# A change to a kernel

A Trainium2 kernel in Tile for eight cores. Each change is traced through the code before it is run; then its result is given, and at the end why.

## The inputs

From the reference program:

~~~python
kernel_name = 'mk_decoder_postln_d1_seqx_r8_51a411'
~~~

The reference program's inputs, by name, type and shape, before any split over the cores:

~~~text
x: bfloat16 [4, 256, 256]
ctx_512: bfloat16 [4, 256, 64]
L0_attn_Wq: bfloat16 [256, 256]
L0_attn_Wk: bfloat16 [256, 64]
L0_attn_Wv: bfloat16 [256, 64]
L0_attn_Wo: bfloat16 [256, 256]
L0_xattn_W0: bfloat16 [8, 64, 32]
L0_xattn_a_self0: bfloat16 [8, 32]
L0_xattn_a_neigh0: bfloat16 [8, 32]
L0_xattn_b0: bfloat16 [8, 32]
L0_xattn_W1: bfloat16 [8, 256, 32]
L0_xattn_a_self1: bfloat16 [8, 32]
L0_xattn_a_neigh1: bfloat16 [8, 32]
L0_xattn_b1: bfloat16 [8, 32]
L0_ffn_gate_w: bfloat16 [256, 8]
L0_ffn_gate_b: bfloat16 [8]
L0_ffn_w1: bfloat16 [8, 256, 1024]
L0_ffn_b1: bfloat16 [8, 1024]
L0_ffn_w2: bfloat16 [8, 1024, 256]
L0_ffn_b2: bfloat16 [8, 256]
~~~

## The kernel

This version passes the check below. Parts that the changes do not touch are left out, as marked.

~~~python
import numpy as np
import concourse.bass as bass
from concourse import mybir
from concourse.kernels.custom_comms.operand import DstId, remote_transfer
from concourse.libnrt import PhysicalAddress, get_dma_mask_from_physical, logical_to_physical_core_id
BF = mybir.dt.bfloat16
F32 = mybir.dt.float32
F32R = mybir.dt.float32r
U32 = mybir.dt.uint32
I32 = mybir.dt.int32
ACT = mybir.ActivationFunctionType
ALU = mybir.AluOpType
AX = mybir.AxisListType
ENG = mybir.EngineType
G8 = [list(range(8))]
ISQ = float(1.0 / np.sqrt(np.float32(8.0)))
# ... lines 17 to 21 left out
def _tables():
# ... lines 23 to 27 left out
    ck, sk = cos.T[pair], sin.T[pair] * sign[:, None]
    rope = np.concatenate([ck, sk], 1)
    row = np.arange(128)
    maskj = (((row % 32) // 8)[:, None] == np.arange(4)[None, :]).astype(np.float32)
    iota = np.broadcast_to(np.arange(8, dtype=np.float32)[None], (128, 8))
    heads = ((row // 8)[:, None] == (row // 8)[None, :]).astype(np.float32)
    misc = np.concatenate([maskj, iota, heads], 1)
    causal, bias = [], []
    for r in range(2):
        causal.append((row[:, None] <= (2 * np.arange(64) + r)[None, :]).astype(np.float32))
        bias.append(np.where(np.arange(256)[None, :] <= (2 * row + r)[:, None], 0.0, -1.0e30).astype(np.float32))
    sel = np.zeros((8, 8, 128), np.float32)
    for h in range(8):
        sel[h, h] = 1.0
    c = np.ascontiguousarray
    return c(rope), c(misc), c(np.stack(causal)), c(np.stack(bias)), sel.reshape(8, 1024)
def _route(arm, rank, sender=None):
    def phys_of(r):
        return logical_to_physical_core_id(arm.logical - arm.logical % 8 + r, arm.node_id_4, trn_type="TRN2")
    phys = phys_of(rank)
    mask = get_dma_mask_from_physical(arm.pa.phys if sender is None else phys_of(sender), phys)
    pa = PhysicalAddress.from_phys(phys)
    return DstId(rid=pa.rid, pnc=pa.pnc), [e for e in range(16) if mask >> e & 1]
def _mask(engines):
    return sum(1 << e for e in engines)
def kernel(tc, ins, outs):
    nc = tc.nc
    out = outs[0]
    rope_np, misc_np, causal_np, bias_np, sel_np = _tables()
    rope_t = nc.inline_tensor(rope_np, name="tab_rope")
    misc_t = nc.inline_tensor(misc_np, name="tab_misc")
    causal_t = nc.inline_tensor(causal_np, name="tab_causal")
    bias_t = nc.inline_tensor(bias_np, name="tab_bias")
    sel_t = nc.inline_tensor(sel_np, name="tab_sel")
# ... lines 62 to 76 stand in the diff
        nc.scalar.dma_start(out=wkk[:], in_=ins["L0_attn_Wk"].rearrange("(k p) n -> p k n", p=128))
        wq = sb.tile([128, 2, 256], BF, name="wq")
        nc.scalar.dma_start(out=wq[:], in_=ins["L0_attn_Wq"].rearrange("(k p) n -> p k n", p=128))
        rope = sb.tile([128, 2, 256], F32, name="rope")
        nc.sync.dma_start(out=rope[:], in_=rope_t[:, :].rearrange("p (s n) -> p s n", s=2))
        misc = sb.tile([128, misc_np.shape[1]], F32, name="misc")
        nc.scalar.dma_start(out=misc[:], in_=misc_t[:, :])
        maskj = misc[:, 0:4]
        iota8 = misc[:, 4:12]
        heads = misc[:, 12:140]
        wv = sb.tile([128, 2, 64], BF, name="wv")
        nc.scalar.dma_start(out=wv[:], in_=ins["L0_attn_Wv"].rearrange("(k p) n -> p k n", p=128))
        pe_par = nc.tensor.snap(nc.tensor.partition_id() % 2)
        dve_par = nc.vector.snap(nc.vector.partition_id() % 2)
        dve_opar = nc.vector.snap(1 - dve_par)
        sp_par = nc.sync.snap(nc.sync.partition_id() % 2)
        sp_opar = nc.sync.snap(1 - sp_par)
        cmask = sb.tile([128, 64], F32, name="cmask")
        nc.sync.dma_start(out=cmask[:], in_=causal_t[bass.ds(sp_par, 1), :, :].rearrange("a p f -> (a p) f"))
        ctx = sb.tile([128, 2, 64], BF, name="ctx")
        ctx_src = ins["ctx_512"][0].rearrange("(i two) d -> i two d", two=2)
        nc.sync.dma_start(out=ctx[:, 0, :], in_=ctx_src[:, bass.ds(sp_par, 1), :])
        nc.sync.dma_start(out=ctx[:, 1, :], in_=ctx_src[:, bass.ds(sp_opar, 1), :])
        w0 = sb.tile([64, 8, 32], BF, name="w0")
        nc.sync.dma_start(out=w0[:], in_=ins["L0_xattn_W0"].rearrange("h f o -> f h o"))
        def bload(key, rows, n):
            t = sb.tile([rows, n], BF, name="bc_" + key)
            ap = ins[key][:]
            if len(ins[key].shape) == 2:
                ap = ap.rearrange("h o -> (h o)")
            nc.sync.dma_start(out=t[:], in_=ap.rearrange("(a n) -> a n", a=1).broadcast_to([rows, n]))
            return t
        as0 = bload("L0_xattn_a_self0", 64, 256)
        an0 = bload("L0_xattn_a_neigh0", 64, 256)
        b0r = bload("L0_xattn_b0", 1, 256)
        xq = sb.tile([128, 256], BF, name="xq")
        nc.sync.dma_start(out=xq[:], in_=ins["x"][0].rearrange("(i two) d -> i two d", two=2)[:, bass.ds(sp_par, 1), :])
        selr = sb.tile([8, 8, 128], F32R, name="selr")
        nc.sync.dma_start(out=selr[:].bitcast(F32), in_=sel_t[:, :].rearrange("k (h n) -> k h n", h=8))
        wo = sb.tile([64, 4, 256], BF, name="wo")
        wo_src = ins["L0_attn_Wo"].rearrange("(g j d) n -> j g d n", g=8, j=4)
        for j in range(4):
            nc.sync.dma_start(out=wo[:, j, :], in_=wo_src[j])
        w1g = sb.tile([128, 2, 8, 32], BF, name="w1g")
        for k in range(2):
            nc.sync.dma_start(out=w1g[:, k], in_=ins["L0_xattn_W1"][:, 128 * k:128 * k + 128, :].rearrange("h f o -> f h o"))
        as1 = bload("L0_xattn_a_self1", 128, 256)
        an1 = bload("L0_xattn_a_neigh1", 128, 256)
        b1r = bload("L0_xattn_b1", 1, 256)
        gb = bload("L0_ffn_gate_b", 128, 8)
        gw = sb.tile([128, 2, 8], BF, name="gw")
        nc.sync.dma_start(out=gw[:], in_=ins["L0_ffn_gate_w"].rearrange("(k p) e -> p k e", p=128))
        fb1 = sb.tile([64, 128], BF, name="fb1")
        nc.sync.dma_start(out=fb1[:], in_=ins["L0_ffn_b1"].rearrange("e (b p) -> (e b) p", p=128))
        fb2 = sb.tile([8, 256], BF, name="fb2")
        nc.sync.dma_start(out=fb2[:], in_=ins["L0_ffn_b2"][:, :])
        cbias = sb.tile([128, 256], F32, name="cbias")
        nc.sync.dma_start(out=cbias[:], in_=bias_t[bass.ds(sp_par, 1), :, :].rearrange("a p f -> (a p) f"))
        fw1 = sb.tile([128, 8, 2, 1024], BF, name="fw1")
        fw2 = sb.tile([128, 8, 8, 256], BF, name="fw2")
# ... lines 137 to 147 stand in the diff
        nc.gpsimd.memset(vdiag[:, :, :, 64:72].bitcast(F32), 1.0)
        eps_t = sb.tile([128, 1], F32, name="eps_t")
        nc.gpsimd.memset(eps_t[:], 1e-5)
        ones_r = sb.tile([1, 128], BF, name="ones_r")
# ... lines 152 to 171 stand in the diff
            for t in range(2):
                nc.tensor.transpose(tp[:, 128 * t:128 * t + 128], x_sb[:, t, 128 * k:128 * k + 128], ident[:])
            if k == 0:
                nc.vector.tensor_copy(xT[:, k, :], tp[:])
            else:
                nc.scalar.copy(xT[:, k, :], tp[:])
        xTo = xT[:].rearrange("p k (i two) -> p k two i", two=2)
        rope_own = rope[:].rearrange("p s (i two) -> p s two i", two=2)
# ... lines 180 to 215 stand in the diff
                rows = slice(32 * gi, 32 * gi + 32)
                if t == 0:
                    nc.tensor.matmul(sc[:], lhsT=kT[rows, b, 0:128], rhs=qbd[rows, b].rearrange("p j q -> p (j q)"), start=True, stop=True, tile_position=(32 * gi, 0))
# ... lines 219 to 251 stand in the diff
        nc.vector.tensor_scalar(okf[:], bdp[:, 0:2], float(np.float32(60.0 / ISQ)), None, op0=ALU.is_le)
        okp = mmt("okp")
# ... lines 254 to 322 stand in the diff
            for g in range(8):
                rows = slice(32 * (g % 4), 32 * (g % 4) + 32)
                for j in range(4):
                    h = 4 * g + j
                    fsc = mmt("fsc")
                    nc.tensor.matmul(fsc[:, 0:256], lhsT=qbd[rows, g // 4, j, :], rhs=kT[rows, g // 4, :], start=True, stop=True, tile_position=(32 * (g % 4), 0))
                    fs = wk.tile([128, 256], F32, name="fs", tag="pt1", bufs=6)
                    nc.vector.tensor_tensor(fs[:], fsc[:, 0:256], cbias[:], op=ALU.add)
                    fm = wk.tile([128, 1], F32, name="fm", bufs=2)
                    nc.vector.tensor_reduce(fm[:], fs[:], axis=AX.X, op=ALU.max)
                    nc.vector.tensor_scalar(fm[:], fm[:], -ISQ, None, op0=ALU.mult)
                    fe = wk.tile([128, 256], F32, name="fe", tag="pt1", bufs=6)
                    nc.scalar.activation(fe[:], fs[:], ACT.Exp, scale=ISQ, bias=fm[:], accum_out=sm[:, h:h + 1])
                    ftp = mmt("ftp")
                    for t in range(2):
                        nc.tensor.transpose(ftp[:, 128 * t:128 * t + 128], fe[:, 128 * t:128 * t + 128], identf[:])
                    fT = wk.tile([128, 2, 128], F32R, name="fT", tag="pt1", bufs=6)
                    nc.vector.tensor_copy(fT[:].rearrange("p t q -> p (t q)"), ftp[:, 0:256])
                    fo = mmt("fo")
                    for t in range(2):
                        nc.tensor.matmul(fo[:, 0:8], lhsT=fT[:, t, :], rhs=vdiag[:, t, g, 0:8], start=(t == 0), stop=(t == 1))
                    nc.vector.tensor_copy(oq[:, g, j, :], fo[:, 0:8])
            nc.vector.reciprocal(sm[:], sm[:])
            oqn = sb.tile([128, 4, 8, 8], F32, name="oqn")
            nc.vector.tensor_tensor(oqn[:].rearrange("p j g d -> p g j d"), oq[:], sm[:].rearrange("p (g j) -> p g j", g=8)[:, :, :, None].broadcast_to([128, 8, 4, 8]), op=ALU.mult)
            for j in range(4):
                fop = mmt("fop")
                nc.tensor.transpose(fop[0:64, 0:128], oqn[:, j].rearrange("p g d -> p (g d)"), identf[:])
                nc.vector.tensor_copy(oT[:, j, :], fop[0:64, 0:128])
# ... lines 352 to 359 stand in the diff
            nc.vector.bn_aggr(mv[:], st[:])
            lv = sb.tile([128, 1], F32, name="lv" + nm)
# ... lines 362 to 403 stand in the diff
                nc.vector.tensor_tensor(z[:], pov[:, :, 0:32], rc[:].broadcast_to([128, 4, 32]), op=ALU.mult)
                mn = sb.tile([128, 128], F32, name=f"mn{l}{half}")
                zf = z[:].rearrange("p h o -> p (h o)")
                nc.vector.tensor_scalar(mn[:], zf, 0.0, None, op0=ALU.min)
                ex = sb.tile([128, 128], F32, name=f"ex{l}{half}")
                nc.scalar.activation(ex[:], mn[:], ACT.Exp)
# ... lines 410 to 440 stand in the diff
                dst, eng = _route(arm, (arm.logical % 8) ^ 1)
                cc.remote_dma_fused([remote_transfer(dst_ids=[dst], dma_engine_mask=_mask(eng[:8]), remote_sem=cc.sems[0].sem, src=t1o[:], dst=t1n[:])])
                cc.remote_dma_fused([remote_transfer(dst_ids=[dst], dma_engine_mask=_mask(eng), remote_sem=cc.sems[1].sem, src=f1o[:], dst=f1n[:])])
# ... lines 444 to 475 stand in the diff
            for q in range(2):
                hp = sct("hp")
                for f in range(4):
                    fb = 4 * q + f
                    for k in range(2):
                        nc.tensor.matmul(hp[:, 128 * f:128 * f + 128], lhsT=fw1[:, e, k, 128 * fb:128 * fb + 128], rhs=x2Tb[:, k, :], start=(k == 0), stop=(k == 1))
                for f in range(4):
                    fb = 4 * q + f
                    nc.scalar.activation(hid[:, fb, :], hp[:, 128 * f:128 * f + 128], ACT.Gelu_apprx_tanh, bias=b1T[:, 8 * e + fb:8 * e + fb + 1])
            hids.append(hid)
        gemm1(0)
        lgp = mmt("lgp")
        for k in range(2):
            nc.tensor.matmul(lgp[:, 0:8], lhsT=x2T[:, k, :], rhs=gwf[:, k, :], start=(k == 0), stop=(k == 1))
        lg = sb.tile([128, 8], F32, name="lg")
        nc.vector.tensor_tensor(lg[:], lgp[:, 0:8], gb[:], op=ALU.add)
        mx8 = sb.tile([128, 8], F32, name="mx8")
        nc.vector.max(mx8[:], lg[:])
        ix8 = sb.tile([128, 8], U32, name="ix8")
        nc.vector.max_index(ix8[:], mx8[:], lg[:])
        ixf = sb.tile([128, 2], F32, name="ixf")
        nc.vector.tensor_copy(ixf[:], ix8[:, 0:2])
        dl = sb.tile([128, 1], F32, name="dl")
        nc.vector.tensor_tensor(dl[:], mx8[:, 0:1], mx8[:, 1:2], op=ALU.subtract)
        th = sb.tile([128, 1], F32, name="th")
        nc.scalar.activation(th[:], dl[:], ACT.Tanh, scale=0.5)
        wt = sb.tile([128, 2], F32, name="wt")
        nc.vector.tensor_scalar(wt[:, 0:1], th[:], 0.5, 0.5, op0=ALU.mult, op1=ALU.add)
        nc.vector.tensor_scalar(wt[:, 1:2], th[:], -0.5, 0.5, op0=ALU.mult, op1=ALU.add)
        oh = sb.tile([128, 2, 8], F32, name="oh")
        for k in range(2):
            nc.vector.tensor_scalar(oh[:, k, :], iota8, ixf[:, k:k + 1], wt[:, k:k + 1], op0=ALU.is_equal, op1=ALU.mult)
        comb = sb.tile([128, 8], F32, name="comb")
        nc.vector.tensor_tensor(comb[:], oh[:, 0, :], oh[:, 1, :], op=ALU.add)
        cbp = mmt("cbp")
        nc.tensor.transpose(cbp[0:8, 0:128], comb[:], identf[:])
        cbT = sb.tile([8, 128], F32R, name="cbT")
        nc.vector.tensor_copy(cbT[:], cbp[0:8, 0:128])
        yb = mmt("yb")
        nc.tensor.matmul(yb[:, 0:256], lhsT=cbT[:], rhs=b2r[:], start=True, stop=True)
        acc = sb.tile([128, 256], F32, name="acc")
        nc.vector.tensor_tensor(acc[:], yb[:, 0:256], x2[:], op=ALU.add)
# ... lines 518 to 528 stand in the diff
        nc.gpsimd.memset(oall[:], 0.0)
        with tc.collective(replica_groups=G8, shared_outs=[oall[:]], sems=1) as cc:
            for arm in tc.SwitchCoreId([ENG.Pool], n=512):
                rank = arm.logical % 8
                dst, eng = _route(arm, 0)
                cc.remote_dma_fused([remote_transfer(dst_ids=[dst], dma_engine_mask=_mask(eng), remote_sem=cc.sems[0].sem, src=ob[:], dst=oall[:, rank, :])])
                if rank == 0:
                    cc.wait_inc(cc.sems[0], sum(len(_route(arm, 0, r)[1]) for r in range(8)), acquire=[oall[:]])
        nc.sync.dma_start(
            out=out.rearrange("b (i two) d -> i b (two d)", two=2),
            in_=oall[:].rearrange("p (b two) d -> p b (two d)", two=2),
        )
~~~

## The check

Each version is built for the chip and then run in the instruction-level simulator with its race detector on. The run must end, and the outputs must be finite and agree with the reference within bounds. A version can fail by a data race, a semaphore race, a deadlock, NaN or inf, wrong values, a read of memory that it has not written, or a refusal by the build. The simulator fills memory that was never written with NaN and refuses most reads of bytes that still belong to an earlier tile. Tile gives a tile its slot at its first write; tiles of one tag take their slots in the order in which the code first writes them, while other ready work may be reordered; a deadlock over slots is found when the kernel is built. The race detector takes semaphore waits and drains, with what follows from them, as order. Queue order serves between TensorE's matmuls and transposes, except in the row-tile case below; on another engine it does not order a compute instruction's write after an earlier compute instruction's read, whatever the distance. It also counts as data races, when nothing orders them, two engines on one PSUM bank and 32-partition quadrant, reads included; two matmuls from different row tiles of one tiling mode into one bank and quadrant; and two Pool instructions in which different Q7 cores both read or both write the same 16 partitions, the cores being counted from each operand's start partition. A wait on an engine's compute instruction covers its earlier compute instructions. Most reads of SBUF or PSUM bytes last written under another tensor's name are refused, padding included.

## Change 1, to the kernel above

~~~diff
--- before.py
+++ after.py
@@ -62,15 +62,27 @@
     with (
         tc.tile_pool(name="sb", bufs=1) as sb,
         tc.tile_pool(name="wk", bufs=3) as wk,
-        tc.tile_pool(name="ps_sc", bufs=5, space=bass.MemoryType.PSUM) as ps_sc,
+        tc.tile_pool(name="ps_sc", bufs=4, space=bass.MemoryType.PSUM) as ps_sc,
         tc.tile_pool(name="ps_mm", bufs=2, space=bass.MemoryType.PSUM) as ps_mm,
-        tc.tile_pool(name="ps_pv", bufs=1, space=bass.MemoryType.PSUM) as ps_pv,
+        tc.tile_pool(name="ps_pv", bufs=2, space=bass.MemoryType.PSUM) as ps_pv,
+        tc.manual_schedule(),
     ):
         def sct(name):
             return ps_sc.tile([128, 512], F32, name=name, tag="sc")
         def mmt(name):
             return ps_mm.tile([128, 512], F32, name=name, tag="mm")
-        nc.scalar.preload_act_table_set("natural_log_exp_and_others")
+        def pvt(name):
+            return ps_pv.tile([128, 512], F32, name=name, tag="pv")
+        wz = sb.tile([128, 512], BF, name="wz")
+        nc.vector.memset(wz[:], 0.0)
+        identf = sb.tile([128, 128], F32, name="identf")
+        nc.gpsimd.memset(identf[:], 0.0)
+        nc.gpsimd.affine_select(out=identf[:], in_=identf[:], compare_op=ALU.not_equal, fill=1.0, base=0, pattern=[[-1, 128]], channel_multiplier=1)
+        ident = sb.tile([128, 128], BF, name="ident")
+        nc.gpsimd.tensor_copy(ident[:], identf[:])
+        warm = pvt("warm")
+        for _ in range(5):
+            nc.tensor.matmul(warm[:], lhsT=wz[:, 0:128], rhs=wz[:], start=True, stop=True)
         x_sb = sb.tile([128, 2, 256], BF, name="x_sb")
         nc.sync.dma_start(out=x_sb[:], in_=ins["x"][0].rearrange("(t p) d -> p t d", p=128))
         wkk = sb.tile([128, 2, 64], BF, name="wkk")
@@ -137,11 +149,7 @@
         for e in range(8):
             nc.sync.dma_start(out=fw1[:, e], in_=ins["L0_ffn_w1"][e].rearrange("(k p) f -> p k f", p=128))
             nc.sync.dma_start(out=fw2[:, e], in_=ins["L0_ffn_w2"][e].rearrange("(b p) d -> p b d", p=128))
-        identf = sb.tile([128, 128], F32, name="identf")
-        nc.gpsimd.memset(identf[:], 0.0)
-        nc.gpsimd.affine_select(out=identf[:], in_=identf[:], compare_op=ALU.not_equal, fill=1.0, base=0, pattern=[[-1, 128]], channel_multiplier=1)
-        ident = sb.tile([128, 128], BF, name="ident")
-        nc.gpsimd.tensor_copy(ident[:], identf[:])
+        nc.scalar.preload_act_table_set("natural_log_exp_and_others")
         vpad = sb.tile([128, 2, 8 * 144], F32R, name="vpad", tag="vpad")
         nc.gpsimd.memset(vpad[:].bitcast(F32), 0.0)
         vdiag = vpad[:].rearrange("p b (g c) -> p b g c", c=144)
@@ -152,20 +160,22 @@
         nc.gpsimd.memset(ones_r[:], 1.0)
         ones_c = sb.tile([128, 1], F32, name="ones_c")
         nc.gpsimd.memset(ones_c[:], 1.0)
-        identr = sb.tile([128, 128], F32R, name="identr")
-        nc.gpsimd.tensor_copy(identr[:], identf[:])
+        identp = sb.tile([128, 128], F32R, name="identp")
+        nc.gpsimd.tensor_scalar(identp[:], identf[:], 0.8, None, op0=ALU.mult)
+        identn = sb.tile([128, 128], F32R, name="identn")
+        nc.gpsimd.tensor_scalar(identn[:], identf[:], -0.8, None, op0=ALU.mult)
         wkr = sb.tile([128, 2, 2, 256], BF, name="wkr")
         wk_src = wkk[:].rearrange("p k (g d) -> p (k g) d", g=8)[:, :, None, :].broadcast_to([128, 16, 4, 8])
         wk_src2 = wkk[:].rearrange("p k (g n two) -> p (k g) n two", g=8, two=2)
         nc.vector.tensor_copy(wkr[:, 0].rearrange("p k (g r d) -> p (k g) r d", g=8, r=4), wk_src)
         wk_dst = wkr[:, 1].rearrange("p k (g r n two) -> p (k g) r n two", g=8, r=4, two=2)
-        for s in range(2):
-            nc.vector.tensor_copy(wk_dst[:, :, :, :, s], wk_src2[:, :, None, :, 1 - s].broadcast_to([128, 16, 4, 4]))
+        for i in range(2):
+            nc.vector.tensor_copy(wk_dst[:, :, :, :, i], wk_src2[:, :, None, :, 1 - i].broadcast_to([128, 16, 4, 4]))
         wqs = sb.tile([128, 2, 256], BF, name="wqs")
         wq_p = wq[:].rearrange("p k (n two) -> p (k n) two", two=2)
         wqs_p = wqs[:].rearrange("p k (n two) -> p (k n) two", two=2)
-        for s in range(2):
-            nc.scalar.copy(wqs_p[:, :, s], wq_p[:, :, 1 - s])
+        for i in range(2):
+            nc.scalar.copy(wqs_p[:, :, i], wq_p[:, :, 1 - i])
         xT = sb.tile([128, 2, 256], BF, name="xT")
         for k in range(2):
             tp = ps_mm.tile([128, 256], BF, name="tp", tag="mm")
@@ -180,36 +190,40 @@
         kT = sb.tile([128, 2, 256], F32R, name="kT")
         qr = sb.tile([128, 2, 128], F32, name="qr")
         qbd = sb.tile([128, 2, 4, 128], F32R, name="qbd", tag="qbd")
-        for b in range(2):
-            kp = mmt("kp")
-            for s in range(2):
+        kps, qps = [], mmt("qp")
+        def proj(b):
+            kp = mmt("kp") if b == 0 else pvt("kp")
+            kps.append(kp)
+            for i in range(2):
                 for k in range(2):
-                    nc.tensor.matmul(kp[:, 256 * s:256 * s + 256], lhsT=wkr[:, s, k, 128 * b:128 * b + 128], rhs=xT[:, k, :], start=(k == 0), stop=(k == 1))
+                    nc.tensor.matmul(kp[:, 256 * i:256 * i + 256], lhsT=wkr[:, i, k, 128 * b:128 * b + 128], rhs=xT[:, k, :], start=(k == 0), stop=(k == 1))
+            for i, w in ((0, wq), (1, wqs)):
+                for k in range(2):
+                    c = 256 * b + 128 * i
+                    nc.tensor.matmul(qps[:, c:c + 128], lhsT=w[:, k, 128 * b:128 * b + 128], rhs=xTo[:, k, bass.ds(pe_par, 1), :], start=(k == 0), stop=(k == 1))
+        def rotate(b):
             kt = wk.tile([128, 2, 256], F32, name="kt", bufs=2)
-            nc.vector.tensor_tensor(kt[:].rearrange("p s n -> p (s n)"), kp[:], rope[:].rearrange("p s n -> p (s n)"), op=ALU.mult)
-            qp = mmt("qp")
-            for s, w in ((0, wq), (1, wqs)):
-                for k in range(2):
-                    nc.tensor.matmul(qp[:, 128 * s:128 * s + 128], lhsT=w[:, k, 128 * b:128 * b + 128], rhs=xTo[:, k, bass.ds(pe_par, 1), :], start=(k == 0), stop=(k == 1))
+            nc.vector.tensor_tensor(kt[:].rearrange("p s n -> p (s n)"), kps[b][:], rope[:].rearrange("p s n -> p (s n)"), op=ALU.mult)
+            nc.gpsimd.tensor_tensor(kT[:, b, :], kt[:, 0, :], kt[:, 1, :], op=ALU.add)
             qt = wk.tile([128, 2, 128], F32, name="qt", bufs=2)
-            nc.vector.tensor_tensor(qt[:].rearrange("p s (a n) -> p s a n", a=1), qp[:, 0:256].rearrange("p (s a n) -> p s a n", s=2, a=1), rope_own[:, :, bass.ds(dve_par, 1), :], op=ALU.mult)
-            nc.gpsimd.tensor_tensor(kT[:, b, :], kt[:, 0, :], kt[:, 1, :], op=ALU.add)
+            nc.vector.tensor_tensor(qt[:].rearrange("p s (a n) -> p s a n", a=1), qps[:, 256 * b:256 * b + 256].rearrange("p (s a n) -> p s a n", s=2, a=1), rope_own[:, :, bass.ds(dve_par, 1), :], op=ALU.mult)
             nc.vector.tensor_tensor(qr[:, b], qt[:, 0, :], qt[:, 1, :], op=ALU.add)
             for j in range(4):
-                if j < 2:
+                if j < 2 or (b == 1 and j < 3):
                     nc.vector.tensor_scalar(qbd[:, b, j, :], qr[:, b], maskj[:, j:j + 1], None, op0=ALU.mult)
+                elif b == 0:
+                    nc.scalar.activation(qbd[:, b, j, :], qr[:, b], ACT.Copy, scale=maskj[:, j:j + 1])
                 else:
-                    nc.scalar.activation(qbd[:, b, j, :], qr[:, b], ACT.Copy, scale=maskj[:, j:j + 1])
-            if b == 0:
-                for t in range(2):
-                    vp = mmt("vp")
-                    for k in range(2):
-                        nc.tensor.matmul(vp[:, 0:64], lhsT=xT[:, k, 128 * t:128 * t + 128], rhs=wv[:, k, :], start=(k == 0), stop=(k == 1))
-                    nc.vector.tensor_copy(vdiag[:, t, :, 0:8], vp[:, 0:64].rearrange("p (g d) -> p g d", g=8))
-        pv = ps_pv.tile([128, 4, 128], F32, name="pv", tag="pv")
-        pvf = pv[:].rearrange("p j q -> p (j q)")
+                    nc.gpsimd.tensor_scalar(qbd[:, b, j, :], qr[:, b], maskj[:, j:j + 1], None, op0=ALU.mult)
+        proj(0)
+        proj(1)
+        vp = pvt("vp")
+        for t in range(2):
+            for k in range(2):
+                nc.tensor.matmul(vp[:, 64 * t:64 * t + 64], lhsT=xT[:, k, 128 * t:128 * t + 128], rhs=wv[:, k, :], start=(k == 0), stop=(k == 1))
+        rotate(0)
         cm4 = cmask[:, None, :].broadcast_to([128, 4, 64])
-        def qk_exp(b, t):
+        def qk(b, t):
             res = []
             for gi in range(4):
                 sc = sct("sc")
@@ -219,33 +233,73 @@
                 else:
                     nc.tensor.matmul(sc[:, 0:256].rearrange("p (j q) -> p j q", j=4), lhsT=kT[rows, b, 128:256], rhs=qbd[rows, b, :, 64:128], start=True, stop=True, tile_position=(32 * gi, 0))
                 res.append(sc)
+            return res
+        def expo(t, scs):
             w = 128 if t == 0 else 64
+            pts = []
             for gi in range(4):
                 pt = wk.tile([128, 4, w], F32R, name=f"pt{t}", tag=f"pt{t}", bufs=6)
-                nc.scalar.activation(pt[:], res[gi][:, 0:4 * w].rearrange("p (j q) -> p j q", j=4), ACT.Exp, scale=ISQ)
-                eng = nc.vector if t == 0 else nc.gpsimd
-                eng.tensor_tensor(pt[:, :, 0:64], pt[:, :, 0:64].bitcast(F32), cm4, op=ALU.mult)
-                res[gi] = pt
-            return res
-        def pv_acc(b, t, pts, first, last):
+                nc.scalar.activation(pt[:], scs[gi][:, 0:4 * w].rearrange("p (j q) -> p j q", j=4), ACT.Exp, scale=ISQ)
+                pts.append(pt)
+            return pts
+        def mask(t, pts):
+            for gi in range(4):
+                eng = nc.gpsimd if (t == 1 and gi % 2) else nc.vector
+                eng.tensor_tensor(pts[gi][:, :, 0:64], pts[gi][:, :, 0:64].bitcast(F32), cm4, op=ALU.mult)
+        def pv_acc(b, t, pts):
             for gi, pt in enumerate(pts):
                 g = 4 * b + gi
-                dst = pvf if t == 0 else pv[:, :, 64:128]
-                src = pt[:].rearrange("p j q -> p (j q)") if t == 0 else pt[:]
-                nc.tensor.matmul(dst, lhsT=vpad[:, t, 136 * g:136 * g + 128], rhs=src, start=(first and gi == 0), stop=(last and gi == 3), skip_group_check=True)
-        waves = [(0, 0), (0, 1), (1, 0), (1, 1)]
-        prev = None
-        for i, (b, t) in enumerate(waves):
-            cur = qk_exp(b, t)
-            if prev is not None:
-                pv_acc(*prev, first=(i == 1), last=False)
-            prev = (b, t, cur)
-        pv_acc(*prev, first=False, last=True)
+                lhs = vpad[:, t, 136 * g:136 * g + 128]
+                if t == 0:
+                    nc.tensor.matmul(pvs[0][:, 0:256].rearrange("p (j q) -> p j q", j=4), lhsT=lhs, rhs=pt[:, :, 0:64], start=(g == 0), stop=(g == 7))
+                    nc.tensor.matmul(pvs[1][:, 0:256].rearrange("p (j q) -> p j q", j=4), lhsT=lhs, rhs=pt[:, :, 64:128], start=(g == 0), stop=False)
+                else:
+                    nc.tensor.matmul(pvs[1][:, 0:256].rearrange("p (j q) -> p j q", j=4), lhsT=lhs, rhs=pt[:], start=False, stop=(g == 7))
+        oT = sb.tile([64, 4, 128], F32R, name="oT")
+        def normalise(half):
+            src = pvs[half]
+            lns = wk.tile([64, 256], F32, name="lns", tag="pt1", bufs=6)
+            nc.scalar.activation(lns[:], src[64:128, 0:256], ACT.Ln)
+            rs = wk.tile([64, 256], F32, name="rs", tag="pt1", bufs=6)
+            nc.scalar.activation(rs[:], lns[:], ACT.Exp, scale=-1.0)
+            nc.vector.tensor_tensor(oT[:, :, 64 * half:64 * half + 64], src[0:64, 0:256].rearrange("p (j q) -> p j q", j=4), rs[:].rearrange("p (j q) -> p j q", j=4), op=ALU.mult)
+        s00 = qk(0, 0)
+        p00 = expo(0, s00)
+        rotate(1)
+        for t in range(2):
+            nc.vector.tensor_copy(vdiag[:, t, :, 0:8], vp[:, 64 * t:64 * t + 64].rearrange("p (g d) -> p g d", g=8))
+        pvs = [pvt("pva"), pvt("pvb")]
+        s10 = qk(1, 0)
+        mask(0, p00)
+        p10 = expo(0, s10)
+        pv_acc(0, 0, p00)
+        tmp0 = sb.tile([64, 2, 8, 32], F32, name="tmp0")
+        for i, a in enumerate((as0, an0)):
+            nc.gpsimd.tensor_tensor(tmp0[:, i], w0[:], a[:].rearrange("p (h o) -> p h o", h=8), op=ALU.mult)
+        kmx = sb.tile([128, 2], F32, name="kmx")
         qmx = sb.tile([128, 2], F32, name="qmx")
-        kmx = sb.tile([128, 2], F32, name="kmx")
+        ctp = ps_mm.tile([64, 2, 128], BF, name="ctp", tag="mm")
+        for r in range(2):
+            nc.tensor.transpose(ctp[:, r, :], ctx[:, r, :], ident[:])
+        mask(0, p10)
+        s01 = qk(0, 1)
+        p01 = expo(1, s01)
+        pv_acc(1, 0, p10)
+        mask(1, p01)
+        cT = sb.tile([64, 2, 128], BF, name="cT")
+        nc.vector.tensor_copy(cT[:], ctp[:])
+        cTr = sb.tile([64, 2, 128], F32R, name="cTr")
+        nc.vector.tensor_copy(cTr[:], ctp[:])
+        wsn0 = sb.tile([64, 16], F32R, name="wsn0")
+        with nc.allow_low_precision("fp32r operand"):
+            nc.vector.tensor_reduce(wsn0[:], tmp0[:].rearrange("p s h o -> p (s h) o"), axis=AX.X, op=ALU.add)
         nc.vector.tensor_reduce(qmx[:], qr[:], axis=AX.X, op=ALU.max, apply_absolute_value=True)
         nc.vector.tensor_reduce(kmx[:], kT[:].bitcast(F32), axis=AX.X, op=ALU.max, apply_absolute_value=True)
         nc.vector.tensor_tensor(qmx[:], qmx[:], kmx[:], op=ALU.mult)
+        s11 = qk(1, 1)
+        normalise(0)
+        p11 = expo(1, s11)
+        pv_acc(0, 1, p01)
         bdp = mmt("bdp")
         nc.tensor.matmul(bdp[:, 0:2], lhsT=heads, rhs=qmx[:], start=True, stop=True)
         okf = sb.tile([128, 2], F32, name="okf")
@@ -254,69 +308,48 @@
         nc.tensor.matmul(okp[0:1, 0:2], lhsT=ones_c[:], rhs=okf[:], start=True, stop=True)
         oki = sb.tile([1, 1], I32, name="oki")
         nc.vector.tensor_reduce(oki[:], okp[0:1, 0:2], axis=AX.X, op=ALU.min)
-        cT = sb.tile([64, 2, 128], BF, name="cT")
-        ctp = ps_mm.tile([64, 2, 128], BF, name="ctp", tag="mm")
-        for r in range(2):
-            nc.tensor.transpose(ctp[:, r, :], ctx[:, r, :], ident[:])
-        nc.vector.tensor_copy(cT[:], ctp[:])
-        cTr = sb.tile([64, 2, 128], F32R, name="cTr")
-        nc.gpsimd.tensor_copy(cTr[:], cT[:])
-        wsn0 = sb.tile([64, 16], F32R, name="wsn0")
-        tmp0 = sb.tile([64, 2, 8, 32], F32, name="tmp0")
-        for i, a in enumerate((as0, an0)):
-            nc.gpsimd.tensor_tensor(tmp0[:, i], w0[:], a[:].rearrange("p (h o) -> p h o", h=8), op=ALU.mult)
-        with nc.allow_low_precision("fp32r operand"):
-            nc.vector.tensor_reduce(wsn0[:], tmp0[:].rearrange("p s h o -> p (s h) o"), axis=AX.X, op=ALU.add)
+        mask(1, p11)
         wor = sb.tile([64, 4, 256], F32R, name="wor")
         nc.gpsimd.tensor_copy(wor[:], wo[:])
+        okv = nc.values_load(oki[0:1, 0:1], engines=[ENG.PE, ENG.Activation, ENG.DVE], min_val=0, max_val=128)
+        pv_acc(1, 1, p11)
+        stp = mmt("stp")
+        nc.tensor.matmul(stp[:, 0:8], lhsT=cTr[:, 0, :], rhs=wsn0[:, 0:8], start=True, stop=True)
+        ttp = mmt("ttp")
+        for r in range(2):
+            nc.tensor.matmul(ttp[0:8, 128 * r:128 * r + 128], lhsT=wsn0[:, 8:16], rhs=cTr[:, r, :], start=True, stop=True)
+        s0 = sb.tile([128, 2, 8], F32, name="s0")
+        t0 = sb.tile([8, 2, 128], F32R, name="t0")
+        nc.vector.tensor_copy(t0[:].rearrange("k r n -> k (r n)"), ttp[0:8, 0:256])
+        nc.vector.tensor_copy(s0[:, 0], stp[:, 0:8])
+        nc.vector.tensor_scalar(s0[:, 1], stp[:, 0:8], -1.0, None, op0=ALU.mult)
         w1r = sb.tile([128, 2, 272], F32R, name="w1r")
         nc.gpsimd.tensor_copy(w1r[:, :, 0:256], w1g[:].rearrange("p k h o -> p k (h o)"))
-        tmp1 = sb.tile([128, 2, 2, 256], F32, name="tmp1", tag="P")
+        tmp1 = sb.tile([128, 2, 2, 256], F32, name="tmp1")
         for i, a in enumerate((as1, an1)):
             for k in range(2):
                 nc.gpsimd.tensor_tensor(tmp1[:, k, i, :], w1g[:, k].rearrange("p h o -> p (h o)"), a[:], op=ALU.mult)
-        with nc.allow_low_precision("fp32r operand"):
-            for k in range(2):
-                nc.vector.tensor_reduce(w1r[:, k, 256:272], tmp1[:, k].rearrange("p s (h o) -> p (s h) o", h=8), axis=AX.X, op=ALU.add)
-        def hl_split(dst, psum):
-            v = psum.rearrange("p (h o) -> p h o", h=8)
-            nc.scalar.copy(dst[:, :, 0:32], v)
-            nc.vector.tensor_tensor(dst[:, :, 33:65], v, dst[:, :, 0:32], op=ALU.subtract)
-        feat0 = sb.tile([128, 2, 8, 66], BF, name="feat0")
-        nc.gpsimd.memset(feat0[:, :, :, 32:33], 1.0)
-        for r in range(2):
-            fp = mmt("fp")
-            nc.tensor.matmul(fp[:, 0:256], lhsT=cT[:, r, :], rhs=w0[:].rearrange("p h o -> p (h o)"), start=True, stop=False)
-            nc.tensor.matmul(fp[:, 0:256], lhsT=ones_r[:], rhs=b0r[:], start=False, stop=True)
-            hl_split(feat0[:, r], fp[:, 0:256])
-        stp = mmt("stp")
-        nc.tensor.matmul(stp[:, 0:8], lhsT=cTr[:, 0, :], rhs=wsn0[:, 0:8], start=True, stop=True)
-        s0 = sb.tile([128, 8], F32, name="s0")
-        nc.vector.tensor_scalar(s0[:], stp[:, 0:8], -0.8, None, op0=ALU.mult)
-        ttp = mmt("ttp")
-        nc.tensor.matmul(ttp[0:8, 0:256], lhsT=wsn0[:, 8:16], rhs=cTr[:].rearrange("p r n -> p (r n)"), start=True, stop=True)
-        t0 = sb.tile([8, 2, 128], F32R, name="t0")
-        nc.vector.tensor_copy(t0[:].rearrange("k r n -> k (r n)"), ttp[0:8, 0:256])
-        def lrelu_scores(l, sneg, tT):
-            A = sb.tile([128, 8, 256], F32R, name=f"A{l}", tag="A")
+        def spread(tT):
             banks = []
             for hp in range(4):
                 tb = sct("tb")
                 for hh in range(2):
-                    nc.tensor.matmul(tb[:, 256 * hh:256 * hh + 256], lhsT=selr[:, 2 * hp + hh, :], rhs=tT[:].rearrange("k r n -> k (r n)"), start=(hh == 0), stop=False, skip_group_check=True)
-                for hh in range(2):
-                    h = 2 * hp + hh
-                    nc.scalar.activation(A[:, h, :], tb[:, 256 * hh:256 * hh + 256], ACT.Relu, bias=sneg[:, h:h + 1], scale=-0.8)
-                    nc.tensor.matmul(tb[:, 256 * hh:256 * hh + 256], lhsT=identr[:], rhs=A[:, h, :], start=False, stop=True, skip_group_check=True)
+                    for r in range(2):
+                        nc.tensor.matmul(tb[:, 256 * hh + 128 * r:256 * hh + 128 * r + 128], lhsT=selr[:, 2 * hp + hh, :], rhs=tT[r], start=(hh == 0 and r == 0), stop=False, skip_group_check=True)
                 banks.append(tb)
             return banks
-        lns = wk.tile([64, 512], F32, name="lns", tag="pt0", bufs=6)
-        nc.scalar.activation(lns[:], pvf[64:128, :], ACT.Ln)
-        rs = wk.tile([64, 512], F32, name="rs", tag="pt0", bufs=6)
-        nc.scalar.activation(rs[:], lns[:], ACT.Exp, scale=-1.0)
-        oT = sb.tile([64, 4, 128], F32R, name="oT")
-        nc.vector.tensor_tensor(oT[:].rearrange("p j q -> p (j q)"), pvf[0:64, :], rs[:], op=ALU.mult)
-        okv = nc.values_load(oki[0:1, 0:1], engines=[ENG.PE, ENG.Activation, ENG.DVE], min_val=0, max_val=128)
+        def bend(l, h, banks, sv, A, act):
+            src = banks[h // 2][:, 256 * (h % 2):256 * (h % 2) + 256]
+            if act:
+                nc.scalar.activation(A[:, h, :], src, ACT.Relu, bias=sv[:, 1, h:h + 1], scale=-1.0)
+            else:
+                nc.vector.tensor_scalar(A[:, h, :], src, sv[:, 0, h:h + 1], 0.0, op0=ALU.add, op1=ALU.min)
+        def addback(h, banks, A, act):
+            dst = banks[h // 2][:, 256 * (h % 2):256 * (h % 2) + 256]
+            nc.tensor.matmul(dst, lhsT=(identp if act else identn)[:], rhs=A[:, h, :], start=False, stop=True, skip_group_check=True)
+        banks0 = spread([t0[:, 0, :], t0[:, 1, :]])
+        normalise(1)
+        A0 = sb.tile([128, 8, 256], F32R, name="A0", tag="A")
         with tc.If(okv < 128):
             oq = sb.tile([128, 8, 4, 8], F32, name="oq")
             sm = sb.tile([128, 32], F32, name="sm")
@@ -352,8 +385,7 @@
         yp = mmt("yp")
         for j in range(4):
             nc.tensor.matmul(yp[:, 0:256], lhsT=oT[:, j, :], rhs=wor[:, j, :], start=(j == 0), stop=(j == 3))
-        banks0 = lrelu_scores(0, s0, t0)
-        def layernorm(dst, src, nm):
+        def ln_stats(src, nm):
             st = sb.tile([128, 6], F32, name="st" + nm)
             nc.vector.bn_stats(st[:], src)
             mv = sb.tile([128, 2], F32, name="mv" + nm)
@@ -362,42 +394,70 @@
             nc.scalar.activation(lv[:], mv[:, 1:2], ACT.Ln, bias=eps_t[:])
             rstd = sb.tile([128, 1], F32, name="rstd" + nm)
             nc.scalar.activation(rstd[:], lv[:], ACT.Exp, scale=-0.5)
+            return mv, rstd
+        def layernorm(dst, src, nm):
+            mv, rstd = ln_stats(src, nm)
             nc.vector.tensor_scalar(dst, src, mv[:, 0:1], rstd[:], op0=ALU.subtract, op1=ALU.mult)
+        for h in range(6):
+            bend(0, h, banks0, s0, A0, True)
+            addback(h, banks0, A0, True)
         x1p = sb.tile([128, 256], F32, name="x1p")
         nc.vector.tensor_tensor(x1p[:], yp[:, 0:256], xq[:], op=ALU.add)
         x1 = sb.tile([128, 256], F32, name="x1")
-        layernorm(x1[:], x1p[:], "1")
+        mv1, rstd1 = ln_stats(x1p[:], "1")
+        for h in range(6, 8):
+            bend(0, h, banks0, s0, A0, False)
+            addback(h, banks0, A0, False)
+        nc.vector.tensor_scalar(x1[:], x1p[:], mv1[:, 0:1], rstd1[:], op0=ALU.subtract, op1=ALU.mult)
         mk = sb.tile([128, 2, 128], F32, name="mk")
         x1v = x1[:].rearrange("p (i two) -> p two i", two=2)
         for i, par in enumerate((dve_par, dve_opar)):
             nc.vector.tensor_scalar(mk[:, i:i + 1, :], x1v[:, bass.ds(par, 1), :], 1.0, 1e10, op0=ALU.subtract, op1=ALU.mult)
         mkf = mk[:].rearrange("p r i -> p (r i)")
-        def gat(l, banks, feats, finish):
+        feat0 = sb.tile([128, 2, 8, 66], BF, name="feat0")
+        nc.gpsimd.memset(feat0[:, :, :, 32:33], 1.0)
+        for r in range(2):
+            fp = mmt("fp")
+            nc.tensor.matmul(fp[:, 0:256], lhsT=cT[:, r, :], rhs=w0[:].rearrange("p h o -> p (h o)"), start=True, stop=False)
+            nc.tensor.matmul(fp[:, 0:256], lhsT=ones_r[:], rhs=b0r[:], start=False, stop=True)
+            fs0 = wk.tile([128, 8, 32], F32, name="fs0", tag="pt1", bufs=6)
+            nc.scalar.copy(fs0[:], fp[:, 0:256].rearrange("p (h o) -> p h o", h=8))
+            nc.gpsimd.tensor_copy(feat0[:, r, :, 0:32], fs0[:])
+            nc.gpsimd.tensor_tensor(feat0[:, r, :, 33:65], fs0[:], feat0[:, r, :, 0:32], op=ALU.subtract)
+        def gat(l, banks, feats, sv, A, finish):
             nm = sb.tile([128, 8], F32, name=f"nm{l}")
             P = sb.tile([128, 8, 256], BF, name=f"P{l}", tag="P")
             e = sb.tile([128, 9, 256], F32, name=f"e{l}", tag="vpad")
-            for h in range(8):
+            pos = {}
+            def a_op(h, act):
+                bend(l, h, banks, sv, A, act)
+                addback(h, banks, A, act)
+            def t_op(h):
                 nc.vector.tensor_tensor_reduce(out=e[:, h, :], in0=banks[h // 2][:, 256 * (h % 2):256 * (h % 2) + 256], in1=mkf, scale=-1.0, scalar=3.0e38, op0=ALU.add, op1=ALU.min, accum_out=nm[:, h:h + 1])
+            def e_op(h):
                 nc.scalar.activation(P[:, h, :], e[:, h, :], ACT.Exp, bias=nm[:, h:h + 1], scale=-1.0)
-            for half in range(2):
-                po = mmt("po")
-                pov = po[:, 0:132].rearrange("p (h c) -> p h c", h=4)
-                for hp in range(2):
-                    ptp = ps_sc.tile([128, 2, 2, 128], BF, name="ptp", tag="sc")
-                    for hh in range(2):
-                        for r in range(2):
-                            nc.tensor.transpose(ptp[:, hh, r, :], P[:, 4 * half + 2 * hp + hh, 128 * r:128 * r + 128], ident[:])
-                    PT = wk.tile([128, 2, 2, 128], BF, name="PT", tag="PT")
-                    if l == 0 and hp == 0:
-                        nc.scalar.copy(PT[:], ptp[:])
-                    else:
-                        nc.vector.tensor_copy(PT[:], ptp[:])
-                    for hh in range(2):
-                        h4 = 2 * hp + hh
-                        h = 4 * half + h4
-                        for r in range(2):
-                            nc.tensor.matmul(pov[:, h4, :], lhsT=PT[:, hh, r, :], rhs=feats[r][:, h, 0:33], start=(r == 0), stop=False, skip_group_check=True)
-                            nc.tensor.matmul(pov[:, h4, 0:32], lhsT=PT[:, hh, r, :], rhs=feats[r][:, h, 33:65], start=False, stop=(r == 1), skip_group_check=True)
+            def p_op(hp, act):
+                ptp = ps_pv.tile([128, 2, 2, 128], BF, name="ptp", tag="pv")
+                for hh in range(2):
+                    for r in range(2):
+                        nc.tensor.transpose(ptp[:, hh, r, :], P[:, 2 * hp + hh, 128 * r:128 * r + 128], ident[:])
+                PT = wk.tile([128, 2, 2, 128], BF, name="PT", tag="PT")
+                if act:
+                    nc.scalar.copy(PT[:], ptp[:])
+                else:
+                    nc.vector.tensor_copy(PT[:], ptp[:])
+                half = hp // 2
+                if hp % 2 == 0:
+                    pos[half] = mmt("po")
+                pov = pos[half][:, 0:132].rearrange("p (h c) -> p h c", h=4)
+                for hh in range(2):
+                    h4 = 2 * (hp % 2) + hh
+                    h = 2 * hp + hh
+                    for r in range(2):
+                        nc.tensor.matmul(pov[:, h4, :], lhsT=PT[:, hh, r, :], rhs=feats[r][:, h, 0:33], start=(h4 == 0 and r == 0), stop=False, skip_group_check=True)
+                        nc.tensor.matmul(pov[:, h4, 0:32], lhsT=PT[:, hh, r, :], rhs=feats[r][:, h, 33:65], start=False, stop=(r == 1), skip_group_check=True)
+            def finish_half(half):
+                pov = pos[half][:, 0:132].rearrange("p (h c) -> p h c", h=4)
                 rc = sb.tile([128, 4, 1], F32, name=f"rc{l}{half}")
                 nc.vector.reciprocal(rc[:], pov[:, :, 32:33])
                 z = sb.tile([128, 4, 32], F32, name=f"z{l}{half}")
@@ -410,31 +470,79 @@
                 hh_ = sb.tile([128, 128], F32, name=f"h{l}{half}")
                 nc.vector.scalar_tensor_tensor(hh_[:], ex[:], -1.0, zf, op0=ALU.add, op1=ALU.max)
                 finish(half, hh_)
+            if l == 0:
+                for h in range(8):
+                    t_op(h)
+                for h in range(4):
+                    e_op(h)
+                p_op(0, True)
+                e_op(4)
+                e_op(5)
+                p_op(1, True)
+                e_op(6)
+                e_op(7)
+                p_op(2, True)
+                p_op(3, False)
+            else:
+                a_op(1, True)
+                a_op(0, False)
+                a_op(2, False)
+                a_op(3, True)
+                t_op(0)
+                t_op(1)
+                a_op(4, False)
+                e_op(0)
+                a_op(5, True)
+                t_op(2)
+                e_op(1)
+                a_op(6, True)
+                t_op(3)
+                e_op(2)
+                a_op(7, True)
+                t_op(4)
+                e_op(3)
+                t_op(5)
+                p_op(0, True)
+                e_op(4)
+                t_op(6)
+                e_op(5)
+                t_op(7)
+                p_op(1, True)
+                e_op(6)
+                e_op(7)
+                p_op(2, True)
+                p_op(3, False)
+            finish_half(0)
+            finish_half(1)
         hT = sb.tile([128, 2, 128], F32R, name="hT")
         def fin0(half, h):
             hTp = mmt("hTp")
             nc.tensor.transpose(hTp[:, 0:128], h[:], identf[:])
             nc.vector.tensor_copy(hT[:, half, :], hTp[:, 0:128])
-        gat(0, banks0, [feat0[:, 0], feat0[:, 1]], fin0)
+        gat(0, banks0, [feat0[:, 0], feat0[:, 1]], s0, A0, fin0)
+        with nc.allow_low_precision("fp32r operand"):
+            for k in range(2):
+                nc.vector.tensor_reduce(w1r[:, k, 256:272], tmp1[:, k].rearrange("p s (h o) -> p (s h) o", h=8), axis=AX.X, op=ALU.add)
         t1p = mmt("t1p")
         for k in range(2):
             nc.tensor.matmul(t1p[0:8, 0:128], lhsT=w1r[:, k, 264:272], rhs=hT[:, k, :], start=(k == 0), stop=(k == 1))
-        t1o = sb.tile([8, 128], F32, name="t1o")
+        t1o = sb.tile([8, 128], F32R, name="t1o")
         nc.vector.tensor_copy(t1o[:], t1p[0:8, 0:128])
         f1p = mmt("f1p")
         nc.tensor.matmul(f1p[:, 0:256], lhsT=ones_r[:], rhs=b1r[:], start=True, stop=False, skip_group_check=True)
-        nc.tensor.matmul(f1p[:, 256:272], lhsT=hT[:, 0, :], rhs=w1r[:, 0, 256:272], start=False, stop=False, skip_group_check=True)
-        nc.tensor.matmul(f1p[:, 256:272], lhsT=hT[:, 1, :], rhs=w1r[:, 1, 256:272], start=False, stop=True, skip_group_check=True)
         for k in range(2):
-            nc.tensor.matmul(f1p[:, 0:256], lhsT=hT[:, k, :], rhs=w1r[:, k, 0:256], start=False, stop=(k == 1), skip_group_check=True)
-        s1 = sb.tile([128, 8], F32, name="s1")
-        nc.vector.tensor_scalar(s1[:], f1p[:, 256:264], -0.8, None, op0=ALU.mult)
+            nc.tensor.matmul(f1p[:, 0:272], lhsT=hT[:, k, :], rhs=w1r[:, k, :], start=False, stop=(k == 1), skip_group_check=True)
+        s1 = sb.tile([128, 2, 8], F32, name="s1")
         f1o = sb.tile([128, 8, 66], BF, name="f1o")
         nc.gpsimd.memset(f1o[:, :, 32:33], 1.0)
         nc.gpsimd.memset(f1o[:, :, 65:66], 0.0)
-        hl_split(f1o, f1p[:, 0:256])
+        f1v = f1p[:, 0:256].rearrange("p (h o) -> p h o", h=8)
+        nc.scalar.copy(f1o[:, :, 0:32], f1v)
+        nc.vector.tensor_copy(s1[:, 0], f1p[:, 256:264])
+        nc.vector.tensor_scalar(s1[:, 1], f1p[:, 256:264], -1.0, None, op0=ALU.mult)
+        nc.vector.tensor_tensor(f1o[:, :, 33:65], f1v, f1o[:, :, 0:32], op=ALU.subtract)
         f1n = sb.tile([128, 8, 66], BF, name="f1n")
-        t1n = sb.tile([8, 128], F32, name="t1n")
+        t1n = sb.tile([8, 128], F32R, name="t1n")
         with tc.collective(replica_groups=G8, shared_outs=[t1n[:], f1n[:]], sems=3) as cc:
             passed = cc.remote_sem_update_broadcast(cc.sems[2]).ins
             for arm in tc.SwitchCoreId([ENG.Pool], n=512):
@@ -444,32 +552,30 @@
             cc.wait_inc(cc.sems[0], 8, acquire=[t1n[:]])
             cc.wait_inc(cc.sems[1], 16, acquire=[f1n[:]])
             cc.wait_inc(cc.sems[2], passed.remote_sem_inc(), block_collective=True)
-        t1 = sb.tile([8, 2, 128], F32R, name="t1")
-        nc.vector.tensor_copy(t1[:, 0, :], t1o[:])
-        nc.vector.tensor_copy(t1[:, 1, :], t1n[:])
-        banks1 = lrelu_scores(1, s1, t1)
+        banks1 = spread([t1o[:], t1n[:]])
+        A1 = sb.tile([128, 8, 256], F32R, name="A1", tag="A")
         x2p = sb.tile([128, 256], F32, name="x2p")
         def fin1(half, h):
             nc.vector.tensor_tensor(x2p[:, 128 * half:128 * half + 128], x1[:, 128 * half:128 * half + 128], h[:], op=ALU.add)
-        gat(1, banks1, [f1o[:], f1n[:]], fin1)
+        gat(1, banks1, [f1o[:], f1n[:]], s1, A1, fin1)
         x2 = sb.tile([128, 256], F32, name="x2")
         layernorm(x2[:], x2p[:], "2")
         nc.scalar.preload_act_table_set("gelu_apprx_tanh_and_others")
+        gwf = sb.tile([128, 2, 8], F32, name="gwf")
+        nc.gpsimd.tensor_copy(gwf[:], gw[:])
+        b2r = sb.tile([8, 256], F32R, name="b2r")
+        nc.gpsimd.tensor_copy(b2r[:], fb2[:])
+        b1p = ps_mm.tile([128, 64], BF, name="b1p", tag="mm")
+        nc.tensor.transpose(b1p[:], fb1[:], ident[0:64, 0:64])
+        b1T = sb.tile([128, 64], F32, name="b1T")
         x2Tp = mmt("x2Tp")
         for k in range(2):
             nc.tensor.transpose(x2Tp[:, 128 * k:128 * k + 128], x2[:, 128 * k:128 * k + 128], identf[:])
         x2Tb = sb.tile([128, 2, 128], BF, name="x2Tb")
         nc.vector.tensor_copy(x2Tb[:].rearrange("p k n -> p (k n)"), x2Tp[:, 0:256])
+        nc.vector.tensor_copy(b1T[:], b1p[:])
         x2T = sb.tile([128, 2, 128], F32, name="x2T")
         nc.vector.tensor_copy(x2T[:].rearrange("p k n -> p (k n)"), x2Tp[:, 0:256])
-        b1p = ps_mm.tile([128, 64], BF, name="b1p", tag="mm")
-        nc.tensor.transpose(b1p[:], fb1[:], ident[0:64, 0:64])
-        b1T = sb.tile([128, 64], F32, name="b1T")
-        nc.vector.tensor_copy(b1T[:], b1p[:])
-        gwf = sb.tile([128, 2, 8], F32, name="gwf")
-        nc.gpsimd.tensor_copy(gwf[:], gw[:])
-        b2r = sb.tile([8, 256], F32R, name="b2r")
-        nc.gpsimd.tensor_copy(b2r[:], fb2[:])
         hids = []
         def gemm1(e):
             hid = wk.tile([128, 8, 128], BF, name="hid", tag="pt0", bufs=6)
@@ -518,11 +624,12 @@
         for e in range(8):
             if e < 7:
                 gemm1(e + 1)
+            else:
+                nc.scalar.preload_act_table_set("natural_log_exp_and_others")
             ye = mmt("ye")
             for fb in range(8):
                 nc.tensor.matmul(ye[:, 0:256], lhsT=hids[e][:, fb, :], rhs=fw2[:, e, fb, :], start=(fb == 0), stop=(fb == 7))
             nc.vector.scalar_tensor_tensor(acc[:], ye[:, 0:256], comb[:, e:e + 1], acc[:], op0=ALU.mult, op1=ALU.add)
-        nc.scalar.preload_act_table_set("natural_log_exp_and_others")
         ob = sb.tile([128, 256], BF, name="ob")
         layernorm(ob[:], acc[:], "3")
         oall = sb.tile([128, 8, 256], BF, name="oall", tag="qbd")
~~~

### Trace

1. The hunks in order, facts only.
 - Pools: `ps_sc` 5→4, `ps_mm` 2, `ps_pv` 1→2; `tc.manual_schedule()` is entered. `wz`, `warm` (tag pv) and five matmuls appear; `identf`/`ident` move up.
 - Act preload moves down; `identp`, `identn` (±0.8) replace `identr`.
 - `proj`/`rotate` split projection from RoPE; `qps` holds both b in one mm bank; kp of b=1 and `vp` go to tag pv.
 - `qk`, `expo`, `mask`, `pv_acc`, `normalise` replace the wave loop; `pva`, `pvb` hold query halves.
 - `spread`, `bend`, `addback` replace `lrelu_scores`; `tmp1` leaves tag P; `values_load` moves up.
 - `ln_stats`; `feat0` through `fs0` (tag pt1); `gat` reordered, `ptp` in tag pv, `pos` in mm.
 - `t1o`, `t1n` become F32R; `f1p` takes 272 columns; `t1` goes.
 - b1p moves before x2Tp; last preload moves inside the loop at e=7.

2. PSUM space: 4+2+2 = 8 banks of [128,512] F32, 2 KiB each. The specification gives 8 banks, so it fits exactly.

3. Tag pv, two slots. First writes: warm, kp(b=1), vp, pva, pvb, then ptp. vp needs warm's matmuls only. pva needs kp(1) released: its sole reader is `kps[b][:]` in `rotate(1)`, written before `pv_acc(0, 0, p00)`. pvb needs vp, read by the two `vdiag` copies, also earlier. The first ptp needs pva, whose readers end in `normalise(0)`; the second needs pvb, done at `normalise(1)`. No cycle.

4. Tag mm, two slots. Order: tp, tp, kp(0), qp, ctp, bdp, okp, stp, ttp, the If's tiles, yp, fp, fp, po, po, hTp, hTp, t1p, f1p. ctp needs kp(0), read in `rotate(0)`; bdp needs qp, last read in `rotate(1)`; okp needs ctp, read by `cT` and `cTr` before. hTp in `finish_half(0)` needs pos[0], whose reciprocal and z product precede `finish`. pos[1] is first written in `p_op(2)`, ahead of hTp, so both slots are then held by po and the first hTp waits only on finished readers. In layer 1 `fin1` takes no PSUM.

5. Tag sc, four slots: s00, s10, s01, s11, then banks0. `s10` comes after `p00 = expo(0, s00)`, s01 after p10, s11 after p01, spread after p11. banks0 stays live over the If, which takes only mmt tiles. banks1 follows gat 0. Closed.

6. Does tag pt0 with `bufs=6` lock? p00 takes 4, `p10 = expo(0, s10)` takes slots 5 and 6, and its third tile needs p00[0] back. That reader is `pv_acc(0, 0, p00)`, written after p10. Engine by engine: ACT stands at p10[2]; PE has issued qk(1,0), whose sc slots were freed by p00's exponentials, and next meets pv_acc(0,0). It needs `mask(0, p00)` (DVE, earlier), vdiag and vpad, and no p10. So PE advances and frees the slot. A cycle arises only if `manual_schedule` were one global order instead of an order per queue; the printed lines do not say.

7. Tag pt1: p01 takes 4, lns and rs take 2, p11 needs four. lns and rs free after ACT and DVE work already written; the remaining two wait for `pv_acc(0, 1, p01)`, behind qk(1,1) on PE, needing `mask(1, p01)` written earlier. DVE does not stand at p11's masks before those. Again no cycle between queues.

8. Accumulation in pva/pvb. pva: start at g=0, stop at g=7 of t=0, read by `normalise(0)` after `pv_acc(1, 0, p10)`. pvb: start at g=0 of (0,0), then 7 further t=0 adds and 8 t=1 adds, stop at (1,1). Query half 1 sees all of keys 0–127 and masked keys 128–255; half 0 sees masked keys 0–127. `mask` covers columns 0:64 in both, as the causal table demands. Right values.

9. Row tiles: qk's four gi use tile positions 0, 32, 64, 96, each into its own bank, and each reuse follows an ACT read. qps and kp groups run in series, and a later start clears bits, not data; no open group is left.

10. spread: `start=(hh == 0 and r == 0)` clears the whole bank's bits once; the other three quarters overwrite. Per the Trainium skill on PSUM, a first_mm matmul clears bits across the whole bank on the 32-partition quadrants it writes; the spread matmuls then set them again, so addback at start False accumulates on set columns. In pos the single start at h4=0, r=0 works alike: columns 0:33 overwrite, 0:32 add. f1p: the ones matmul clears the bank, columns 256:272 overwrite at k=0 and add at k=1.

11. Leaky form: ACT gives relu(-t-s), times 0.8; DVE gives min(t+s,0), times -0.8. Both yield lrelu(s+t)-s, and the row constant s drops in the softmax. `sv[:, 1]` is -s and `sv[:, 0]` is s in s0 and s1, both written before the first bend.

12. Layer 1 order: every `t_op(h)` follows `a_op(h)`; every e_op follows its t_op; p_op(0) needs P0,P1, p_op(1) needs P2,P3, p_op(2) P4,P5, p_op(3) P6,P7, all earlier. ACT and DVE on one bank in bend(1)/bend(0) are serialised by the same-bank dependency of a tensor. A1 follows A0 on one slot, A0's addbacks being long done.

13. Operands. GpSimd takes kt, qr, fs0, identf, all SBUF; `fs0` exists precisely so that Pool does not read PSUM. All Pool operands start at partition 0, so cores coincide. `normalise` has one PSUM tensor input in its product. cTr is now read from PSUM by DVE, legal.

14. F32R through the remote DMA: could it be refused as a cast? The Trainium skill's DMA page says a float32r destination always casts, and casting belongs to GpSimd's DMAs; this remote transfer is issued under `SwitchCoreId([ENG.Pool]`. Bytes are 4 per element either way. How remote_transfer treats the dtype is not printed, so some doubt stays. The semaphore counts (8, 16) are untouched.

15. Activation tables: the last gelu is in gemm1(7), written at e=6; the preload sits at e=7. Layernorm 3 follows. The first preload precedes all Exp/Ln. `b1T` is written before `gemm1(0)`.

16. Removed names: `identr`, `hl_split`, `pvf`, `lrelu_scores`, `t1` have no remaining reader; the If uses identf, vdiag, qbd, kT, oT, sm. `oT` is created before the If. Growth in SBUF is about 4 KiB for tmp1, 1 KiB for wz and 0.5 KiB for identn against 1 KiB for t1: small.

17. Weighing: no certain fault was met. The riskiest points are p10[2] and p11's last tiles waiting on later-written PE work, closed by PE's independence of them in `pv_acc(0, 0, p00)` and `pv_acc(0, 1, p01)`, and the F32R remote transfer. If either breaks, a deadlock at build is the likelier. The forecast is a pass.

Verdict before the run: it passes the check (chance of passing: 62 in 100).

### Result

The version passed the check.

## Why change 1 passed

A near version deadlocked:

~~~text
concourse.bass_interp.DeadlockException: Deadlock detected!
Tile P0_1124 (needed by I-1134, InstActivation from kernel.py::438) is waiting for a slot of tag 'P' of pool 'sb' (bufs=1); all of that tag's slots are held by tmp1_445.
If the tiles on a line above must be live at the same time, raise bufs= for their tag or give some of them another tag.
Core 0, ins I-1135, InstActivation from kernel.py::438 deadlocked waiting for instruction I-1134, InstActivation from kernel.py::438 to start in instruction I-1135
Core 0, ins I-1136, InstActivation from kernel.py::438 deadlocked waiting for instruction I-1135, InstActivation from kernel.py::438 to start in instruction I-1136
[cut]
~~~

From that version to this one:

~~~diff
--- before.py
+++ after.py
@@ -326,5 +326,5 @@
         w1r = sb.tile([128, 2, 272], F32R, name="w1r")
         nc.gpsimd.tensor_copy(w1r[:, :, 0:256], w1g[:].rearrange("p k h o -> p k (h o)"))
-        tmp1 = sb.tile([128, 2, 2, 256], F32, name="tmp1", tag="P")
+        tmp1 = sb.tile([128, 2, 2, 256], F32, name="tmp1")
         for i, a in enumerate((as1, an1)):
             for k in range(2):
~~~

The place where the near version broke is SBUF tag `P`, which has one slot because pool `sb` has `bufs=1`. Change 1 moves the last readers of `tmp1`, the `nc.vector.tensor_reduce(w1r[:, k, 256:272], ...)` pair, to after `gat(0, ...)`. Inside that call `e_op(0)` makes the first write of `P0`, tagged `"P"`.

In the near version `tmp1` still had `tag="P"`. The message says `P0_1124`, needed by activation I-1134, waits for tag 'P', held by `tmp1_445`. I-1135 and I-1136 wait for their predecessors to start.

The rest is cut. From the code the cycle likely closes on VectorE: the reductions stand behind layer 0's `p_op(3, False)` copy and both `finish_half` calls, which need `P0`. The release would come after the work that needs it.

The passing line, `tmp1 = sb.tile([128, 2, 2, 256], F32, name="tmp1")`, takes its own tag, the variable name, so `P0` finds its slot empty. The cost is a further 4,096 bytes per partition.

The kernel before the change kept `tag="P"` safely: it had no `tc.manual_schedule()`, and its reductions were written directly after the multiplies, before any `P` tile. The deciding rule, that tiles of one tag share its `bufs` slots, comes from the code and the message.

The trace in hindsight. The trace follows tags `pv`, `mm`, `sc`, `pt0` and `pt1` in steps 3 to 7 and finds no cycle, which the pass bears out, but passes over the one that decided the near version. Step 1 notes "`tmp1` leaves tag P" and step 16 counts its 4 KiB correctly; no step asks why the tag had to go or follows the reductions past `gat(0, ...)`.

Step 5, "which takes only mmt tiles": false as worded; the If also takes `fs`, `fe` and `fT` from tag `pt1`. Of PSUM it holds.

Step 6 rests on a guess about `manual_schedule`, and step 14 on unprinted `remote_transfer` behaviour. The pass settles both doubts for build and simulator; no chip was run.

To carry over. When a change moves a tile's last reader later in a fixed order, list every tile sharing its tag and check that none is first written, with all of that tag's slots held, before that reader while the reader's queue waits on it.
